# A change to a kernel

A Trainium2 kernel in raw Bass for eight cores. Each change is traced through the code before it is run; then its result is given, and at the end why.

## The inputs

The reference program's inputs, by name, type and shape, before any split over the cores:

~~~text
L0_attn_hidden_states: float32 [8, 2048, 1024]
L0_attn_ln1_g: float32 [1024]
L0_attn_ln1_b: float32 [1024]
L0_attn_ln2_g: float32 [1024]
L0_attn_ln2_b: float32 [1024]
L0_attn_q_U: float32 [1024, 16, 48]
L0_attn_q_V: float32 [16, 48, 64]
L0_attn_q_b: float32 [16, 64]
L0_attn_k_U: float32 [1024, 16, 48]
L0_attn_k_V: float32 [16, 48, 64]
L0_attn_k_b: float32 [16, 64]
L0_attn_v_U: float32 [1024, 16, 48]
L0_attn_v_V: float32 [16, 48, 64]
L0_attn_v_b: float32 [16, 64]
L0_attn_out_U: float32 [1024, 768]
L0_attn_out_V: float32 [768, 1024]
L0_attn_out_b: float32 [1024]
L0_attn_fc1_U: float32 [1024, 512]
L0_attn_fc1_V: float32 [512, 4096]
L0_attn_fc1_b: float32 [4096]
L0_attn_fc2_U: float32 [4096, 512]
L0_attn_fc2_V: float32 [512, 1024]
L0_attn_fc2_b: float32 [1024]
L0_ffn_W_r: float32 [1024, 1024]
L0_ffn_W_k: float32 [1024, 1024]
L0_ffn_W_v: float32 [1024, 1024]
L0_ffn_mu_r: float32 [1024]
L0_ffn_mu_k: float32 [1024]
~~~

## The kernel

This version passes the check below. Parts that the changes do not touch are left out, as marked.

~~~python
import numpy as np
from contextlib import ExitStack
import concourse.bass as bass
import concourse.mybir as mybir
from concourse.bass_utils import run_bass_kernel_spmd
F32 = mybir.dt.float32
BF16 = mybir.dt.bfloat16
AF = mybir.ActivationFunctionType
ALU = mybir.AluOpType
D = 1024
T = 2048
CH = 8
NH = 16
DH = 64
RQ = 48
HQ = 24
NM = 6
VC = 8 * (RQ + 1)
NP = 8
NB = 4
TB = 512
NT = 16
EPS = 1e-5
WTENSORS = ["wrT", "wkT", "wvT", "kUT", "qU", "vU", "qVTb", "kVT", "vVT", "qVP",
            "outU", "outV", "fc1U", "fc1V", "fc2U", "fc2V",
            "smalls", "bconsts", "outb_row", "fc2b_row"]
def _f32(a):
    a = np.asarray(a)
    assert a.dtype == np.float32, a.dtype
    return a
def feat_chunks(A):
    A = np.ascontiguousarray(_f32(A))
    C, X = A.shape
    return np.ascontiguousarray(A.reshape(C // 128, 128, X).transpose(1, 0, 2).reshape(128, -1))
def vec_cols(v):
    v = _f32(v).reshape(-1)
    return np.ascontiguousarray(v.reshape(-1, 128).T)
def first_pair(n):
    return 128 * n // (2 * RQ)
def pair_diag(blocks, width):
    P = np.zeros((128, NP * 128), np.float32)
    for h in range(NH):
        s, p = h % 2, h // 2
        P[64 * s:64 * s + 64, 128 * p + 64 * s:128 * p + 64 * s + width] = blocks[h]
    return P
def prep_host(inputs):
# ... lines 47 to 66 left out
    g["kVT"] = pair_diag([kV[h].T for h in range(NH)], RQ)
    g["qVTb"] = pair_diag([np.concatenate([qV[h].T, qb[h][:, None]], axis=1) for h in range(NH)],
                          RQ + 1)
    qVP = np.zeros((128, 2 * NM, 128), np.float32)
# ... lines 71 to 90 left out
    def add(name, arr):
        arr = _f32(arr)
        reg[name] = sum(c.shape[1] for c in cols)
        cols.append(arr)
# ... lines 95 to 108 left out
    def addb(name, arr):
        breg[name] = sum(c.shape[1] for c in bcols)
        bcols.append(_f32(arr))
    q = np.arange(128)
    addb("tri", (q[None, :] >= q[:, None]).astype(np.float32))
    addb("kb", vec_cols(kb.reshape(-1)))
    qbd = np.zeros((128, NH), np.float32)
# ... lines 116 to 143 left out
        self.add = sem(n + "_add")
class Ffn:
    pass
def build_program(host):
    nc = bass.Bass("TRN2", target_bir_lowering=False)
    es = ExitStack()
    def sem(name):
        return es.enter_context(nc.semaphore(name))
    x_in = nc.dram_tensor("x_in", [T, D], F32, kind="ExternalInput").ap()
    x_out = nc.dram_tensor("x_out", [T, D], F32, kind="ExternalOutput").ap()
    dram = {}
    for name in WTENSORS:
        dram[name] = nc.dram_tensor(name, list(host[name].shape), F32, kind="ExternalInput").ap()
    xs = nc.dram_tensor("xs", [T, D], F32, kind="Internal").ap()
# ... lines 158 to 160 left out
    K = 1024
    def place(name, cols, dtype, off):
        n = cols * (4 if dtype == F32 else 2)
        assert off + n <= room, (name, off, n, room)
        return nc.alloc_sbuf_tensor_at(name, [128, cols], dtype, offset=off)
    o = base
    def const(name, cols, dtype):
        nonlocal o
        t = place(name, cols, dtype, o)
        o = (o + cols * (4 if dtype == F32 else 2) + 31) // 32 * 32
        return t
    csts = const("csts", host["smalls"].shape[1], F32)
    bcst = const("bcst", host["bconsts"].shape[1], BF16)
    bo_bc = const("bo_bc", D, F32)
    fb_bc = const("fb_bc", D, F32)
    ident = const("ident", 128, BF16)
    st6 = const("st6", 48, F32)
    mvA, rsA, nmA = const("mvA", 32, F32), const("rsA", 16, F32), const("nmA", 16, F32)
    mvB, vvB, sdB = const("mvB", 32, F32), const("vvB", 32, F32), const("sdB", 32, F32)
    rzB, nnB = const("rzB", 32, F32), const("nnB", 32, F32)
    sdA, sdC, sdD = const("sdA", 16, F32), const("sdC", 16, F32), const("sdD", 16, F32)
    mvC, rsC, nmC = const("mvC", 32, F32), const("rsC", 16, F32), const("nmC", 16, F32)
# ... lines 183 to 185 left out
    WB = [const("WB%d" % i, CH * 8, BF16) for i in range(2)]
# ... lines 187 to 189 left out
    R = o
    def at(name, cols, dtype, kb):
        return place(name, cols, dtype, R + int(kb * K))
    X = at("X", NT * D, F32, 0)
# ... lines 194 to 204 left out
    QK = [at("QK%d" % i, 2 * T, BF16, (24, 32, 128, 176)[i]) for i in range(4)]
    QS = [at("QS%d" % j, 2 * TB, BF16, 144 + 2 * j) for j in range(NB)]
    CN = [at("CN%d" % b, 6 * TB, BF16, (40, 48, 56, 160)[b]) for b in range(NB)]
# ... lines 208 to 211 left out
    VA = [at("VA%d" % i, NT * 512, BF16, 88 + 16 * i) for i in range(2)]
# ... lines 213 to 216 left out
    AT = [at("AT%d" % i, 1024, BF16, 152 + 2 * i) for i in range(4)]
# ... lines 218 to 224 left out
    S = [at("S%d" % t, D, F32, kb) for t, kb in enumerate(
# ... lines 226 to 232 left out
    HM = [at("HM%d" % i, 1024, BF16, (8, 10, 80, 82)[i]) for i in range(4)]
# ... lines 234 to 253 left out
    with ExitStack() as ps:
        DB = [ps.enter_context(nc.psum_tensor("db%d" % i, [128, 2 * TB], F32)) for i in range(4)]
    with ExitStack() as ps:
        PT = [ps.enter_context(nc.psum_tensor("pt%d" % i, [128, 4 * TB], BF16)) for i in range(4)]
    with ExitStack() as ps:
        SD = ps.enter_context(nc.psum_tensor("sd", [128, 5 * TB], F32))
        CT = ps.enter_context(nc.psum_tensor("ct", [128, TB], F32))
        UB = [ps.enter_context(nc.psum_tensor("ub%d" % i, [128, TB], F32)) for i in range(2)]
    def scol(name, j=0):
        off = sreg[name] + j
        return csts[:, off:off + 1]
    nc.const_aps.register(F32, 0.0, scol("zero"))
    nc.const_aps.register(F32, 1.0, scol("one"))
    def bsl(name, j0, n):
        off = breg[name] + j0
        return bcst[:, off:off + n]
    def c3(t, n=TB):
        return t[:, :].rearrange("p (c t) -> p c t", t=n)
    def rows4(ap, b):
        return ap[TB * b:TB * (b + 1), :].rearrange("(k p) d -> p k d", p=128)
# ... lines 274 to 285 left out
    d_pk = [sem("d_pk%d" % b) for b in range(NB)]
    d_s = d_ku + d_qU + [sem("d_s%d" % t) for t in range(7, NT)]
    reloaded = [48 if t < 7 else 16 for t in range(NT)]
    d_acc = [sem("d_acc%d" % b) for b in range(NB)]
    d_f1U, d_f2V = sem("d_f1U"), sem("d_f2V")
# ... lines 291 to 296 left out
    def pe_k(pe, F, f, b, p):
        if p == 0:
            pe.wait_ge(F.xk, b + 1)
        if b:
            pe.wait_ge(F.sig if p % 2 == 0 else F.kv, 4 * (b - 1) + 3 + p // 2)
        for h in range(2):
            dk = 2 * p + h
            for c in range(CH):
                m = pe.matmul(DB[p][:, TB * h:TB * (h + 1)], f.wk(c, dk),
                              f.XK[:, TB * c:TB * (c + 1)], start=c == 0, stop=c == CH - 1)
        m.then_inc(F.k, 1)
    def pe_r(pe, F, f, b, t):
# ... lines 309 to 314 left out
        XR = f.XR[b % 2]
# ... lines 316 to 321 left out
    def pe_v(pe, F, f, b, t):
        if t == 0:
            pe.wait_ge(F.sq, 4 * b + 4)
        if t >= 2:
            pe.wait_ge(F.kv, 4 * b + t - 1)
        for c in range(CH):
            for h in range(2):
                m = pe.matmul(DB[2 * t % 4 + 1][:, TB * h:TB * (h + 1)],
                              f.KA[:, TB * c + 128 * t:TB * c + 128 * (t + 1)],
                              f.wv(c)[:, TB * h:TB * (h + 1)], start=c == 0, stop=c == CH - 1)
        m.then_inc(F.v, 1)
    def act_relu(act, F, f, b, p):
        n = 4 * b + p
        if n >= 2:
            act.wait_ge(F.sq, n - 1)
        act.activation(f.krl[p % 2][:, :], DB[p][:, :], AF.Relu)._wait_ge(F.k, n + 1).then_inc(F.relu, 1)
    def act_sig(act, F, f, b, t):
        n = 4 * b + t
        if n >= 2:
            act.wait_ge(F.kv, n - 1)
        act.activation(f.rt[t % 2][:, :], DB[2 * t % 4][:, :],
                       AF.Sigmoid)._wait_ge(F.r, n + 1).then_inc(F.sig, 1)
    def dve_sq(dve, F, f, b, p):
        kr = f.krl[p % 2][:, :]
        dve.tensor_tensor(f.KA[:, 2 * TB * p:2 * TB * (p + 1)], kr, kr,
                          ALU.mult)._wait_ge(F.relu, 4 * b + p + 1).then_inc(F.sq, 1)
    def dve_kv(dve, F, f, b, t):
        n, k = 4 * b + t, len(f.tt)
        if n >= k:
            dve.wait_ge(F.add, n - k + 1)
        dve.wait_ge(F.sig, n + 1)
        dve.scalar_tensor_tensor(f.tt[n % k][:, :], DB[2 * t % 4 + 1][:, :], 0.5, f.rt[t % 2][:, :],
                                 ALU.mult, ALU.mult)._wait_ge(F.v, n + 1).then_inc(F.kv, 1)
    def pool_add(pool, F, f, b, t):
        xt = f.x(4 * b + t)
        pool.tensor_tensor(xt, xt, f.tt[(4 * b + t) % len(f.tt)][:, :],
                           ALU.add)._wait_ge(F.kv, 4 * b + t + 1).then_inc(F.add, 1)
    def dve_bn(dve, F, xt, mv, n, slot):
        for k in range(2):
            dve.bn_stats(st6[:, 12 * slot + 6 * k:12 * slot + 6 * k + 6],
                         xt[:, TB * k:TB * (k + 1)]).then_inc(F.bn, 1)
        F.bn_n += 2
        dve.bn_aggr(mv, st6[:, 12 * slot:12 * slot + 12])._wait_ge(F.bn, F.bn_n).then_inc(F.ag, 1)
        F.ag_n += 1
    def act_sd(act, F, mv, sd, t0, t1, ag):
        mv3 = mv[:, :].rearrange("p (t s) -> p t s", s=2)
        act.activation(sd[:, t0:t1], mv3[:, t0:t1, 1], AF.Sqrt, bias=scol("eps"),
                       scale=1.0)._wait_ge(F.ag, ag).then_inc(F.sd, 1)
    def dve_rs(dve, F, mv, sd, rs, nm, t0, t1):
        mv3 = mv[:, :].rearrange("p (t s) -> p t s", s=2)
        F.rs_n += 1
        dve.reciprocal(rs[:, t0:t1], sd[:, t0:t1])._wait_ge(F.sd, F.rs_n).then_inc(F.rs, 1)
        dve.scalar_tensor_tensor(nm[:, t0:t1], mv3[:, t0:t1, 0], -1.0, rs[:, t0:t1], ALU.mult,
                                 ALU.mult)._wait_ge(F.rs, F.rs_n).then_inc(F.nm, 1)
    for F in (F0, F3):
        F.bn_n = F.ag_n = F.rs_n = 0
    MIX = 21
    def dve_mix_k(dve, F, f, b, kv=None):
        m0 = MIX * b
        Z, XK, XR = c3(f.zT[b % 2]), c3(f.XK), c3(f.XR[b % 2])
# ... lines 382 to 395 left out
        for c in range(CH):
            m = dve.tensor_scalar(XK[:, c, :], XR[:, c, :], scol("muk", c), None, ALU.mult)
            m.then_inc(F.mx, 1)
            if c == 0:
# ... lines 400 to 404 left out
    def dve_mix_r(dve, F, f, b, kv=None):
        m0 = MIX * b + 12
        Z, XR = c3(f.zT[b % 2]), c3(f.XR[b % 2])
        h0 = halo[b % 2][:, :].rearrange("p (c o) -> p c o", o=1)
        for c in range(CH):
            dve.tensor_scalar(XR[:, c, :], XR[:, c, :], scol("mur", c), None,
                              ALU.mult).then_inc(F.mx, 1)
        if kv:
            dve_kv(dve, F, f, b - 1, kv)
# ... lines 414 to 418 left out
    def group(kind, b):
        return groups.index((kind, b))
    t_id, t_z, t_pe, t_ev = sem("t_id"), sem("t_z"), sem("t_pe"), sem("t_ev")
    b_vv, b_sd, b_rz, b_nz, b_aff = sem("b_vv"), sem("b_sd"), sem("b_rz"), sem("b_nz"), sem("b_aff")
    def dve_stats_a(dve, b, k):
        t = 4 * b + k
        if b == 0:
            dve.wait_ge(d_x[k], 16)
        elif k == 0:
            dve.wait_ge(d_x[3 + b], 16)
        dve_bn(dve, F0, f0.x(t), mvA[:, 2 * t:2 * t + 2], t, k)
    def act_sd_a(act, b, k=None):
        if b == 0:
            act_sd(act, F0, mvA, sdA, k, k + 1, k + 1)
        else:
            act_sd(act, F0, mvA, sdA, 4 * b, 4 * b + 4, 4 * (group("A", b) + 2))
    def dve_rs_a(dve, b, k=None):
        if b == 0:
            dve_rs(dve, F0, mvA, sdA, rsA, nmA, k, k + 1)
        else:
            dve_rs(dve, F0, mvA, sdA, rsA, nmA, 4 * b, 4 * b + 4)
    def two(t, b):
        return t[:, :].rearrange("p (k t) -> p k t", k=2)[:, :, 4 * b:4 * b + 4]
    def dve_stats_b(dve, b, k):
        t = 4 * b + k
        dve.wait_ge(F0.add, t + 1)
        dve_bn(dve, F0, f0.x(t), mvB[:, 2 * t:2 * t + 2], t, k)
        if k == 3:
            var = mvB[:, :].rearrange("p (t s) -> p t s", s=2)[:, 4 * b:4 * b + 4, 1]
            dve.tensor_scalar(vvB[:, 4 * b:4 * b + 4], var, 1.0, EPS, ALU.mult,
                              ALU.add)._wait_ge(F0.ag, F0.ag_n).then_inc(b_vv, 1)
            dve.tensor_scalar(vvB[:, 16 + 4 * b:20 + 4 * b], var, 1.0 + EPS, EPS * EPS, ALU.mult,
                              ALU.add).then_inc(b_vv, 1)
    def act_sd_b(act, b):
        act.activation(two(sdB, b), two(vvB, b), AF.Sqrt)._wait_ge(b_vv, 2 * b + 2).then_inc(b_sd, 1)
    def dve_rs_b(dve, b):
        mean = mvB[:, :].rearrange("p (t s) -> p t s", s=2)[:, 4 * b:4 * b + 4, 0]
        dve.reciprocal(two(rzB, b), two(sdB, b))._wait_ge(b_sd, b + 1).then_inc(b_rz, 1)
        dve.scalar_tensor_tensor(two(nnB, b), mean.unsqueeze(1).to_broadcast([128, 2, 4]), -1.0,
                                 two(rzB, b), ALU.mult, ALU.mult)._wait_ge(b_rz, b + 1).then_inc(b_nz, 1)
    def dve_aff1(dve, b):
        for k in range(4):
            dve.wait_ge(d_tr[k], 16 * (group("B", b) + 1))
        for c in range(CH):
            m = dve.tensor_scalar(x1T[b][:, TB * c:TB * (c + 1)], x1T[b][:, TB * c:TB * (c + 1)],
                                  scol("g1", c), scol("b1", c), ALU.mult, ALU.add)
        m.then_inc(b_aff, 1)
    def act_z0(act, k):
        act.activation(zt[k][:, :], f0.x(k), AF.Identity, bias=nmA[:, k:k + 1],
                       scale=rsA[:, k:k + 1])._wait_ge(F0.nm, k + 1).then_inc(t_z, 1)
    def pe_t0(pe, k):
        for c in range(CH):
            m = pe.transpose(PT[k][:, 128 * c:128 * (c + 1)], zt[k][:, 128 * c:128 * (c + 1)],
                             ident[:, :])
            if c == 0:
                m._wait_ge(t_z, k + 1)
        m.then_inc(t_pe, 1)
    def dve_t0(dve, k):
        dve.tensor_copy(c3(f0.zT[0])[:, :, 128 * k:128 * (k + 1)],
                        PT[k][:, 0:1024].rearrange("p (c t) -> p c t", t=128))._wait_ge(
                            t_pe, k + 1).then_inc(t_ev, 1)
    def act_z(act, kind, b, ks):
        g = group(kind, b)
        rs, nm, t0 = (rsA, nmA, 0) if kind == "A" else (rzB, nnB, 16)
        for k in ks:
            t = 4 * b + k
# ... lines 485 to 494 left out
    def sp_tr(sp, kind, b):
        g = group(kind, b)
        dst = c3(f0.zT[b % 2] if kind == "A" else x1T[b])
        if kind == "A" and b >= 2:
            sp.wait_ge(F0.xr, b - 1)
        if kind == "B" and b:
            sp.wait_ge(d_sp[b // 2 if b == 1 else b - 2], 16)
            sp.wait_ge(F0.z, 4 * group("B", 1 if b == 3 else 0) + 4)
        for k in range(4):
            sp.wait_ge(F0.z, 4 * g + k + 1)
            sp.dma_start_transpose(dst[:, :, 128 * k:128 * (k + 1)], zt[k][:, :]).then_inc(d_tr[k], 16)
    def sp_spill(sp, b):
        sp.wait_ge(F0.add, 4 * b + 4)
        sp.dma_start(rows4(xs, b), X[:, 4 * D * b:4 * D * (b + 1)].rearrange(
            "p (k d) -> p k d", d=D)).then_inc(d_sp[b], 16)
    def sp_x(sp, b):
        sp.dma_start(X[:, 4 * D * b:4 * D * (b + 1)].rearrange("p (k d) -> p k d", d=D),
                     rows4(x_in, b)).then_inc(d_x[3 + b], 16)
# ... lines 513 to 526 left out
    def pe_phase0(pe):
# ... lines 528 to 534 left out
        for b in range(NB):
# ... lines 536 to 548 left out
            for t in range(4):
                if b == NB - 1 and t == 1:
                    pe.wait_ge(u_ev, len(early))
                pe_v(pe, F0, f0, b, t)
    def act_phase0(act):
# ... lines 554 to 656 left out
    STEPS = 20
    def step_of(p, j, n):
        return STEPS * p + j * (j + 1) + n
    early = [("G", 0), ("G", 1), ("kb",), ("Wk", 0, 0), ("Wk", 0, 1), ("cc",)] + [
        ("Wk", p, h) for p in range(1, 4) for h in range(2)]
    prelude = [("K", 0, 0), ("Q", 0, 0)] + [("V", 0, t) for t in range(4)]
    slots = [[] for _ in range(STEPS * NP)]
    RATIO = (1.4, 1.18, 1.15, 1.15, 1.1, 1.09, 1.05, 0.97)
    def block_units(j):
        return [("K", 0, j), ("Q", 0, j)] + [("V", 0, t) for t in range(4 * j, 4 * j + 4)]
    def matmuls(u):
        return {"Q": CH, "K": CH, "V": CH, "W": 6, "ob": 6, "bo": 6, "fb": 4}.get(u[0], 1)
    def cost(u):
        return {"V": 392, "Wk": 512, "A": 512, "ob": 400, "bo": 512, "fb": 800}.get(u[0], 512) + 6.0
    def room(g, ratio):
        j = [j for j in range(NB) if g % STEPS >= j * (j + 1)][-1]
        n = g % STEPS - j * (j + 1)
        cols = 1024 if n < 2 * j else 896 if n == 2 * j else 384
        return ratio * (4 * cols + 210.0) - (2 * cols + 500.0)
    def fill(jobs, first, last, ratio):
        long, short = ([x for x in jobs if (matmuls(x[2]) == 1) == k] for k in (False, True))
        left, cur, i = 0.0, None, 0
        for g in range(first, last + 1):
            left += room(g, ratio(g))
            tail = min([x for x in short if x[0] <= g], key=lambda x: x[1], default=None)
            if tail and left < cost(tail[2]) and g < tail[1]:
                tail = None
            if tail:
                left -= cost(tail[2])
            while left > 0 or (cur and due <= g) or any(x[1] <= g for x in long):
                if cur is None:
                    ready = [x for x in long if x[0] <= g]
                    if not ready:
# ... lines 690 to 700 left out
                if i == matmuls(cur):
                    assert g <= due, (cur, g, due)
                    cur = None
            if tail:
                assert g <= tail[1], (tail, g)
                short.remove(tail)
                slots[g].append((tail[2], 0, 1))
        assert not long and not short and cur is None, (long, short, cur)
    def chunk_jobs(m):
        since = (0, 11, STEPS, 2 * STEPS, 3 * STEPS, 4 * STEPS)[m]
        first = (0, 1, 2, 4, 5, 6)[m]
        return [(since, step_of(first, j, 0) - 3, (kind, m, j)) for j in range(NB) for kind in "KQ"]
# ... lines 713 to 715 left out
    jobs = [j for m in range(1, NM) for j in chunk_jobs(m)]
    jobs += [(STEPS + 2 * (2 * p + h - 8), STEPS + 2 * (2 * p + h - 8) + 3, ("Wk", p, h))
             for p in range(4, 8) for h in range(2)]
    jobs += [(STEPS * 2, step_of(4, t // 4, 0) - 4, ("V", 1, t)) for t in range(NT)]
    merge = [("A", jc, h) for jc in range(6) for h in range(2)] + [("ob",), ("bo", 0), ("bo", 1), ("fb",)]
    since = {"A": STEPS * 4 + 14, "ob": STEPS * 5 + 18, "bo": STEPS * 6 + 5, "fb": STEPS * 6 + 6}
    for i, u in enumerate(merge):
        g = since[u[0]] + (2 * i if u[0] == "A" else 2 * u[1] if u[0] == "bo" else 0)
        jobs.append((g, g + {"A": 6, "ob": 5, "bo": 8}.get(u[0], 12), u))
    jobs += [(STEPS * 6 + 10, STEPS * 8 - 2, ("W", hc, h)) for hc in range(6) for h in range(2)]
    fill(jobs, 11, STEPS * 8 - 2, lambda g: RATIO[g // STEPS])
    unit_no, unit_bank, unit_prev = {}, {}, {}
    starts = [(u, True, True) for u in early + prelude] + [
        (u, i == 0, n == matmuls(u)) for s in slots for u, i, n in s]
    on_bank, opened = [None, None], None
    own = {("K", 0, 0): 0, ("Q", 0, 0): 1}
    for u, first, last in starts:
# ... lines 733 to 735 left out
        if first:
            if opened is not None:
                k = 1 - unit_bank[opened]
            else:
# ... lines 740 to 744 left out
        if last:
            unit_no[u] = len(unit_no)
            if opened == u:
                opened = None
    NU = len(unit_no)
    u_pe, u_ev = sem("u_pe"), sem("u_ev")
    a_qk, a_exp, a_msk, a_av = sem("a_qk"), sem("a_exp"), sem("a_msk"), sem("a_av")
    c_tr, c_rc, c_mu, c_n = sem("c_tr"), sem("c_rc"), sem("c_mu"), sem("c_n")
    v_one, v_kb, v_b, v_w, v_sc = sem("v_one"), sem("v_kb"), sem("v_b"), sem("v_w"), sem("v_sc")
    f_b2, f_g2 = sem("f_b2"), sem("f_g2")
    def unit_psum(u):
        return SD[:, TB * own[u]:TB * (own[u] + 1)] if u in own else UB[unit_bank[u]]
    def done(*u):
        return unit_no[u] + 1
    def merged_for(n):
        return (1, 2, 3, 5, 6, 7)[n]
    def pe_unit(pe, u, i0=0, i1=None):
        g, n = unit_no[u], matmuls(u)
        if i1 is None:
            i1 = n
        bank, kind = unit_psum(u), u[0]
        if i0 == 0:
            if u in own:
                pe.wait_ge(F0.sig, 15)
            elif unit_prev[u]:
                pe.wait_ge(u_ev, done(*unit_prev[u]))
            elif g == 0:
                pe.wait_ge(F0.relu, 16)
# ... lines 773 to 793 left out
        elif kind == "Wk":
            p = u[1]
            if u[2] == 0:
                pe.wait_ge(d_ku[p % 4], 16 * (p // 4 + 1))
                if p == 0:
                    pe.wait_ge(u_ev, done("G", 1))
            for i in range(4):
                c = 4 * u[2] + i
                m = pe.matmul(bank[:, 128 * i:128 * (i + 1)], kUT[p][:, 128 * c:128 * (c + 1)],
                              Gs[:, 128 * p:128 * (p + 1)], start=True, stop=True)
        elif kind in ("Q", "K"):
# ... lines 805 to 807 left out
            if kind == "K":
                if j == 0 and i0 == 0:
                    pe.wait_ge(u_ev, done("Wk", merged_for(n_), 1))
                w, step, w0 = Wk[n_ // 3], 384, 128 * (n_ % 3)
            else:
# ... lines 813 to 845 left out
        elif kind == "fb":
# ... lines 847 to 849 left out
            for pc in range(i0, i1):
                for c in range(CH):
                    for i, part in enumerate((b2hi, b2lo)):
                        m = pe.matmul(bank[:, pc:pc + 1],
                                      f1U[:, 512 * c + 128 * pc:512 * c + 128 * (pc + 1)],
                                      part[:, c:c + 1], start=c == 0 and i == 0,
                                      stop=c == CH - 1 and i == 1)
        elif kind == "bo":
            if u[1] == 0 and i0 == 0:
                pe.wait_ge(d_oV, 96)
                pe.wait_ge(u_ev, done("ob"))
            for jc in range(i0, i1):
                for o in (0, 64):
# ... lines 863 to 873 left out
    def dve_unit(dve, u):
# ... lines 875 to 895 left out
        elif kind in ("Q", "K"):
# ... lines 897 to 901 left out
            else:
                if n == 0 and j == 0:
                    dve.wait_ge(u_ev, done("kb"))
                m = dve.tensor_scalar(QS[j][:, TB:2 * TB], bank[:, :], kbq[:, n:n + 1], None, ALU.add)
        elif kind == "V":
            if u[2] == 0:
# ... lines 908 to 922 left out
        elif kind == "fb":
            m = dve.tensor_copy(pbias[:, :], bank[:, 0:4])
        elif kind == "bo":
            if u[1] == 0:
                dve.wait_ge(d_bconst, 48)
            sl = bo_bc[:, TB * u[1]:TB * (u[1] + 1)]
            m = dve.tensor_tensor(sl, bank[:, :], sl, ALU.add)
        else:
            m = dve.tensor_copy(Wo[:, D * u[1] + TB * u[2]:D * u[1] + TB * (u[2] + 1)], bank[:, :])
        m._wait_ge(u_pe, g + 1).then_inc(u_ev, 1)
        if kind == "fb":
            for c in range(CH):
                sl = f1U[:, 512 * c:512 * (c + 1)]
                m = dve.tensor_scalar(sl, sl, scol("g2", c), None, ALU.mult)
            m.then_inc(f_g2, 1)
    def dve_beta(dve, g):
        dve.wait_ge(u_ev, done("Wk", 4 * g + 3, 1))
        v4 = vU[:, CH * VC * g:CH * VC * (g + 1)].rearrange("p (c h e) -> p c h e", h=8, e=RQ + 1)
        dve.tensor_copy(v4[:, :, :, RQ], WB[g][:, :].rearrange("p (c h) -> p c h", h=8))._wait_ge(
            d_vU[g], 64 if g else 16).then_inc(v_b, 1)
    def va4(g, j):
        return VA[g][:, 2048 * j:2048 * (j + 1)].rearrange("p (t e) -> p t e", e=32)
    def act_w(act, g, j):
        v4 = va4(g, j)[:, :, HQ]
        act.activation(v4, v4, AF.Exp, scale=0.125)._wait_ge(
            u_ev, done("V", g, 4 * j + 3)).then_inc(v_w, 1)
    def dve_w(dve, g, j, i):
        v4 = va4(g, j)[:, 32 * i:32 * (i + 1), :]
        dve.tensor_tensor(v4[:, :, 0:HQ], v4[:, :, 0:HQ],
                          v4[:, :, HQ:HQ + 1].to_broadcast([128, 32, HQ]),
                          ALU.mult)._wait_ge(v_w, 4 * g + j + 1).then_inc(v_sc, 1)
    def dve_b2(dve):
        b2 = csts[:, sreg["b2"]:sreg["b2"] + CH]
        dve.tensor_copy(b2hi[:, :], b2).then_inc(f_b2, 1)
        dve.tensor_tensor(b2t[:, :], b2, b2hi[:, :], ALU.subtract)._wait_ge(f_b2, 1).then_inc(f_b2, 1)
        dve.tensor_copy(b2lo[:, :], b2t[:, :])._wait_ge(f_b2, 2).then_inc(f_b2, 1)
    def tile_no(p, j, i):
        return 40 * p + 2 * j * (j + 1) + i
    def diag(j, i):
        return max(0, i - 4 * j)
    def sd_bank(q, s):
        return (2 * q + s) % 5
    def split(q):
        return q % 2 == 1 or q % 5 == 2
# ... lines 967 to 971 left out
    NEXP = n
# ... lines 973 to 1007 left out
    def dve_mask(dve, p, j, i):
        d = i - 4 * j
        if d >= 0:
            sl = c3(AT[tile_no(p, j, i) % 4])[:, :, 128 * d:128 * (d + 1)]
            dve.tensor_tensor(sl, sl, bsl("tri", 0, 128).unsqueeze(1).to_broadcast([128, 2, 128]),
                              ALU.mult)._wait_ge(a_exp, exps[tile_no(p, j, i), 1]).then_inc(a_msk, 1)
    def pe_av(pe, p, j, i):
        q, off, k = tile_no(p, j, i), 128 * diag(j, i), 4 * p + j
# ... lines 1016 to 1032 left out
    def quarters(t):
        return t[:, :].rearrange("p (c q) -> p c q", q=32)
    def dve_inv(dve, k):
        dve.transpose(ctt[k % 2][:, :], CT[:, :])._wait_ge(
            a_av, tile_no(k // 4, k % 4, 4 * (k % 4) + 3) + 1).then_inc(c_tr, 1)
        dve.reciprocal(rq[k % 2][:, :], quarters(ctt[k % 2])[:, :, HQ])._wait_ge(
            c_tr, k + 1).then_inc(c_rc, 1)
    def dve_norm(dve, k):
        p, j = k // 4, k % 4
        dve.tensor_tensor(quarters(cb[k % 2]), quarters(ctt[k % 2]),
                          rq[k % 2][:, :].unsqueeze(2).to_broadcast([128, TB // 32, 32]),
                          ALU.mult)._wait_ge(c_rc, k + 1).then_inc(c_mu, 1)
        if k == 1:
            dve.wait_ge(d_sp[3], 16)
        if p:
            dve.wait_ge(d_pk[j], 16 * packs(p))
        dve.transpose(cs[j][:, :], cb[k % 2][:, :])._wait_ge(c_mu, k + 1).then_inc(c_n, 1)
    last_step = [step_of(k // 4, k % 4, 2 * (k % 4) + 1) for k in range(32)]
    def pieces(p):
        out = []
        for q in range(4):
            r0 = 96 * p + HQ * q
            n = min(HQ, 128 - r0 % 128)
            out.append((q, 0, r0, n))
            if n < HQ:
                out.append((q, n, r0 + n, HQ - n))
        return out
    def packs(p):
        return sum(len(pieces(i)) for i in range(p))
    def sp_pack(sp, k):
        p, j = k // 4, k % 4
        sp.wait_ge(c_n, k + 1)
        for q, i, r, n in pieces(p):
            sp.dma_start(CN[j][r % 128:r % 128 + n, TB * (r // 128):TB * (r // 128 + 1)],
                         cs[j][32 * q + i:32 * q + i + n, :]).then_inc(d_pk[j], 16)
    def head_rows(n):
        out, r = [], 128 * n
        while r < 128 * (n + 1):
            k = min(RQ - r % RQ, 128 * (n + 1) - r)
            out.append((r // RQ, r % RQ, r % 128, k))
            r += k
        return out
    def moves(n):
        return sum(len(head_rows(i)) for i in range(n))
    def sp_shift(sp, n, j):
        sp.wait_ge(u_ev, max(done("Q", n, j), done("K", n, j)))
        if n == 0 and j == 0:
            for b in (1, 2):
                sp.wait_ge(d_sp[b], 16)
                sp.wait_ge(F0.z, 4 * group("B", b) + 4)
        if n == 2 and j == 0:
            sp.wait_ge(F0.add, 16)
        if n >= 3 and j == 0:
            sp.wait_ge(a_qk, 40 * (head_rows(n)[-1][0] // 2 - 3))
        for h, i, r, k in head_rows(n):
            q0 = 64 * (h % 2) + i
            sp.dma_start(
                QK[h // 2 % 4][q0:q0 + k, :].rearrange("p (a t) -> p a t", a=2)[:, :, TB * j:TB * (j + 1)],
                QS[j][r:r + k, :].rearrange("p (a t) -> p a t", a=2)).then_inc(d_sh[j], 16)
    def sp_phase1(sp):
        for g in range(STEPS * NP + NORM):
            for u, i0, i1 in slots[g] if g < STEPS * NP else []:
                if u[0] == "Q" and i1 == CH:
                    sp_shift(sp, u[1], u[2])
            for k in range(32):
                if last_step[k] + NORM == g:
                    sp_pack(sp, k)
    INV, NORM = 1, 2
    HS = {STEPS * 6 + 12 + 9 * t // 4: t for t in range(12)}
    def steps():
        for p in range(NP):
            for j in range(NB):
                for n in range(2 * (j + 1)):
                    yield p, j, n
    def pe_phase1(pe):
        for u in prelude:
            pe_unit(pe, u)
        before = None
        for p, j, n in steps():
            pe_qk(pe, p, j, 2 * n)
            pe_qk(pe, p, j, 2 * n + 1)
            for u, i0, i1 in slots[step_of(p, j, n)]:
                pe_unit(pe, u, i0, i1)
            if before:
                pe_av(pe, before[0], before[1], 2 * before[2])
                pe_av(pe, before[0], before[1], 2 * before[2] + 1)
            before = (p, j, n)
        pe_av(pe, before[0], before[1], 2 * before[2])
        pe_av(pe, before[0], before[1], 2 * before[2] + 1)
    v_end = {u[1:]: g for g, s in enumerate(slots) for u, i0, i1 in s if u[0] == "V" and i1 == CH}
    def weighed(g, lag):
        return [(u[0], u[1] // 4) for u, e in v_end.items() if u[1] % 4 == 3 and e + lag[u[0]] == g]
    def act_phase1(act):
        for p, j, n in steps():
            g = step_of(p, j, n)
            for v in weighed(g, (1, 99999)):
                act_w(act, *v)
            act_exp(act, p, j, 2 * n)
            act_exp(act, p, j, 2 * n + 1)
            for v in weighed(g, (99999, 1)):
                act_w(act, *v)
    def dve_ends(dve, g):
        for k in range(32):
            if last_step[k] + INV == g:
                dve_inv(dve, k)
    def dve_norms(dve, g):
        for k in range(32):
            if last_step[k] + NORM == g:
                dve_norm(dve, k)
    v_first = min(g for g, s in enumerate(slots) for u, i0, i1 in s if u[:2] == ("V", 1))
    def dve_phase1(dve):
        for p, j, n in steps():
            g = step_of(p, j, n)
            for u, i0, i1 in slots[g]:
                if i1 == matmuls(u):
                    dve_unit(dve, u)
            dve_ends(dve, g)
            for v in ([(0, 0)] if g == 0 else weighed(g, (1, 99999))):
                dve_w(dve, *v, 0)
                dve_w(dve, *v, 1)
            if g == v_first - 1:
                dve_beta(dve, 1)
            if g == 3:
                dve_aff1(dve, NB - 1)
            dve_mask(dve, p, j, 2 * n)
            dve_mask(dve, p, j, 2 * n + 1)
            for i in range(2):
                for v in weighed(g, (99999, 2 + i)):
                    dve_w(dve, *v, i)
            dve_norms(dve, g)
            if g in HS:
                dve_hs(dve, HS[g])
        for g in range(STEPS * NP, STEPS * NP + NORM):
            dve_ends(dve, g)
            dve_norms(dve, g)
    def pool_kut(pool, p):
        pool.dma_start(kUT[p][:, :], dram["kUT"][:, D * p:D * (p + 1)]).then_inc(d_ku[p % 4], 16)
    def pool_qu(pool, n):
        if n >= 3:
            pool.wait_ge(u_pe, done("Q", n - 3, NB - 1))
        pool.dma_start(qU[n % 3][:, :], dram["qU"][:, 1024 * n:1024 * (n + 1)]).then_inc(d_qU[n % 3], 16)
    def pool_vu(pool, g, i=None):
        w0, n = CH * VC * g, CH * VC
        sl = slice(w0, w0 + n) if i is None else slice(w0 + n // 4 * i, w0 + n // 4 * (i + 1))
        pool.dma_start(vU[:, sl], dram["vU"][:, sl]).then_inc(d_vU[g], 16)
    def act_va(act, g):
        act.wait_ge(d_bconst, 16)
        v4 = VA[g][:, :].rearrange("p (t e) -> p t e", e=32)
        act.activation(v4[:, :, HQ:32],
                       bsl("vpad", 0, 32 - HQ).unsqueeze(1).to_broadcast([128, 256, 32 - HQ]),
                       AF.Identity)._wait_ge(F0.r if g == 0 else F0.v, 16).then_inc(v_one, 1)
    def pool_phase0(pool):
        pool.wait_ge(d_x[1], 16)
        for p in range(4):
            pool.dma_start(wk0[:, 2048 * p:2048 * (p + 1)],
                           dram["wkT"][:, 2048 * p:2048 * (p + 1)]).then_inc(d_wk[p], 16)
        for i in range(2):
            pool.dma_start(wr0[:, 4096 * i:4096 * (i + 1)],
                           dram["wrT"][:, 4096 * i:4096 * (i + 1)]).then_inc(d_wr, 16)
        pool.dma_start(X[:, 4 * D:8 * D].rearrange("p (k d) -> p k d", d=D),
                       rows4(x_in, 1)).then_inc(d_x[4], 16)
        for i in range(2):
            pool.dma_start(wv0[:, 4096 * i:4096 * (i + 1)],
                           dram["wvT"][:, 4096 * i:4096 * (i + 1)]).then_inc(d_wv, 16)
        pool.dma_start(bcst[:, :], dram["bconsts"]).then_inc(d_bconst, 16)
        for b in range(NB):
            for t in range(4):
                if b == 2 and t == 0:
                    pool.wait_ge(F0.r, 12)
                    for k in range(4):
                        pool.wait_ge(d_tr[k], 16 * (group("A", 3) + 1))
                    pool.dma_start(qVTb[:, :], dram["qVTb"]).then_inc(d_hV, 16)
                    pool.dma_start(kVT[:, :], dram["kVT"]).then_inc(d_hV, 16)
                    pool.dma_start(qVP[:, :], dram["qVP"]).then_inc(d_hV, 16)
                    pool_kut(pool, 0)
                    pool_kut(pool, 1)
                if b == 3 and t == 0:
                    pool.wait_ge(F0.xr, 4)
                    pool_kut(pool, 2)
                    pool_kut(pool, 3)
                    pool.wait_ge(d_bconst, 16)
                    pool.tensor_copy(kbB[:, :].rearrange("p (g e) -> p g e", e=128),
                                     bsl("kb", 0, NP).unsqueeze(2).to_broadcast(
                                         [128, NP, 128])).then_inc(v_kb, 1)
# ... lines 1217 to 1220 left out
                    pool_qu(pool, 0)
                if b < NB - 1 and t == 0:
                    pool.wait_ge(F0.xk, b + 2)
                pool_add(pool, F0, f0, b, t)
    def pool_at(pool, p, i):
        pool.wait_ge(a_qk, 40 * p + i)
    def pool_f1v(pool, q, i):
        pool.dma_start(f1V[q][:, 1024 * i:1024 * (i + 1)],
                       dram["fc1V"][:, 4096 * q + 1024 * i:4096 * q + 1024 * (i + 1)]).then_inc(d_f1V[q], 16)
    def pool_phase1(pool):
        pool.wait_ge(F0.add, 16)
        for k in range(4):
            pool.wait_ge(d_tr[k], 16 * (group("B", NB - 1) + 1))
        pool.dma_start(rows4(xs, NB - 1), X[:, 4 * D * (NB - 1):4 * D * NB].rearrange(
            "p (k d) -> p k d", d=D)).then_inc(d_sp[NB - 1], 16)
        for n in (1, 2):
            pool_at(pool, 0, 4 + 8 * (n - 1))
            pool_qu(pool, n)
        for p in range(4, 8):
            pool_at(pool, 0, 18 + 4 * (p - 4))
            pool_kut(pool, p)
        for i in range(4):
            pool_at(pool, 1, 4 + 6 * i)
            pool_vu(pool, 1, i)
        pool_at(pool, 1, 30)
        pool.dma_start(bo_bc[:, :], dram["outb_row"].partition_broadcast(128)).then_inc(d_bconst, 16)
        pool.dma_start(fb_bc[:, :], dram["fc2b_row"].partition_broadcast(128)).then_inc(d_bconst, 16)
        for n in range(3, NM):
            pool_qu(pool, n)
            if n == 4:
                pool.wait_ge(u_pe, done("Wk", 7, 1))
                pool.dma_start(vVT[:, :], dram["vVT"]).then_inc(d_hV, 16)
        pool.wait_ge(a_av, 160)
        for i in range(6):
            pool_at(pool, 4, 4 + 2 * i)
            pool.dma_start(oU[:, 1024 * i:1024 * (i + 1)],
                           dram["outU"][:, 1024 * i:1024 * (i + 1)]).then_inc(d_oU, 16)
        for jc in range(2):
            pool_at(pool, 4, 16 + 2 * jc)
            pool.dma_start(oVp[jc][:, :], dram["outV"][:, D * jc:D * (jc + 1)]).then_inc(d_oV, 16)
        for i in range(4):
            pool_at(pool, 4, 20 + 2 * i)
            pool.dma_start(f1U[:, 1024 * i:1024 * (i + 1)],
                           dram["fc1U"][:, 1024 * i:1024 * (i + 1)]).then_inc(d_f1U, 16)
        pool.wait_ge(u_pe, done("Q", NM - 1, 0))
        for jc in range(2, 6):
            pool_at(pool, 5, 2 * jc)
            pool.dma_start(oVp[jc][:, :], dram["outV"][:, D * jc:D * (jc + 1)]).then_inc(d_oV, 16)
        pool.wait_ge(u_pe, done("Q", NM - 1, NB - 1))
        for t in range(NT - 1):
            pool_at(pool, 6, 16 + 2 * t) if t < 12 else pool_at(pool, 7, 2 * (t - 12))
            pool_reload(pool, t)
        for q in range(2):
            for i in range(4):
                pool_at(pool, 7, 6 + 8 * q + 2 * i)
                pool_f1v(pool, q, i)
    o_hs, o_pe, o_h, o_z = sem("o_hs"), sem("o_pe"), sem("o_h"), sem("o_z")
    o_bn, o_ag, o_sd, o_rs, o_nm = sem("o_bn"), sem("o_ag"), sem("o_sd"), sem("o_rs"), sem("o_nm")
    m_f, m_p1, m_h, m_g, m_a = sem("m_f"), sem("m_p1"), sem("m_h"), sem("m_g"), sem("m_a")
    m_p2a, m_p2d, m_op, m_o, m_fb = sem("m_p2a"), sem("m_p2d"), sem("m_op"), sem("m_o"), sem("m_fb")
    first_jobs = ([("OP", t) for t in range(8)] + [("F", 0, 0), ("F", 0, 1)]
                  + [("OP", t) for t in range(8, 12)] + [("F", 1, 0), ("F", 1, 1)]
                  + [("OP", t) for t in range(12, 16)] + [("F", 2, 0), ("F", 2, 1)])
    def mlp_jobs():
        for b in range(NB):
            yield ("H", b, 0)
            yield ("H", b, 1)
            if b:
                yield ("O", b - 1, 0)
                yield ("O", b - 1, 1)
            for i in range(16):
                yield ("A", b, i)
                if i + 2 < 16:
                    if b and i in (1, 2):
                        yield ("O", b - 1, i + 1)
                    yield ("H", b, i + 2)
            if b == 0:
                yield ("F", 3, 0)
                yield ("F", 3, 1)
    job_db, job_prev, in_db = {}, {}, [None] * 4
    for n, u in enumerate(first_jobs):
        job_db[u], job_prev[u] = n % 4, in_db[n % 4]
        in_db[n % 4] = u
    n = 0
    acc_prev = in_db[2:4]
    for u in mlp_jobs():
        if u[0] != "A":
            job_db[u], job_prev[u] = n % 2, in_db[n % 2]
            in_db[n % 2] = u
            n += 1
    for t in range(4):
        u = ("O", NB - 1, t)
        job_db[u], job_prev[u] = 2 + t % 2, ("O", NB - 1, t - 2) if t >= 2 else None
    def job_out(u):
        if u[0] == "OP":
            return o_h, u[1] + 1
        if u[0] == "F":
            return m_p1, 2 * u[1] + u[2] + 1
        if u[0] == "H":
            return m_g, 2 * (16 * u[1] + u[2] + 1)
        return m_o, 4 * u[1] + u[2] + 1
    def pe_job(pe, u):
        if job_prev[u]:
            pe.wait_ge(*job_out(job_prev[u]))
        elif u[0] == "OP":
            if u[1] < 3:
                pe.wait_ge(a_exp, NEXP)
            if u[1] == 2:
                pe.wait_ge(c_tr, 32)
            if u[1] == 3:
                pe.wait_ge(u_ev, NU)
        bank, kind = DB[job_db[u]], u[0]
        if kind == "OP":
# ... lines 1334 to 1337 left out
            if t == 0:
                pe.wait_ge(u_ev, NU)
            for i in range(6):
                for h in range(2):
                    m = pe.matmul(bank[:, TB * h:TB * (h + 1)],
                                  CN[b][:, TB * i + 128 * (t % 4):TB * i + 128 * (t % 4 + 1)],
                                  Wo[:, D * i + TB * h:D * i + TB * (h + 1)],
                                  start=i == 0, stop=i == 5)
            m.then_inc(o_pe, 1)
        elif kind == "F":
            b = u[1]
# ... lines 1349 to 1423 left out
    def act_zu(act, n, wait, t, rs, nm):
        if n >= 4:
            act.wait_ge(d_tu[n % 4], 16 * (n // 4))
        elif n >= 2:
            act.wait_ge(c_n, 32)
        act.activation(zu[n % 4][:, :], S[t][:, :], AF.Identity, bias=nm[:, t:t + 1],
                       scale=rs[:, t:t + 1])._wait_ge(*wait).then_inc(o_z, 1)
    def act_p1(act, b, ks=(0, 1)):
        for k in ks:
            for h in range(2):
                pc = 2 * k + h
                m = act.activation(P1[b][:, TB * pc:TB * (pc + 1)],
                                   DB[job_db[("F", b, k)]][:, TB * h:TB * (h + 1)], AF.Identity,
                                   bias=pbias[:, pc:pc + 1], scale=1.0)
                if h == 0:
                    m._wait_ge(m_f, 2 * b + k + 1)
            m.then_inc(m_p1, 1)
    def act_gelu(act, b, i):
        n = 16 * b + i
        if n >= 4:
            act.wait_ge(m_a, n - 3)
        for e in range(2):
            m = act.activation(HM[i % 4][:, TB * e:TB * (e + 1)],
                               DB[job_db[("H", b, i)]][:, TB * e:TB * (e + 1)], AF.Gelu_apprx_tanh,
                               bias=scol("fc1b", 2 * i + e), scale=1.0).then_inc(m_g, 1)
            if e == 0:
                m._wait_ge(m_h, n + 1)
    def act_op_sd(act, t):
        act.activation(sdC[:, t:t + 1], mvC[:, 2 * t + 1:2 * t + 2], AF.Sqrt, bias=scol("eps"),
                       scale=1.0)._wait_ge(o_ag, t + 1).then_inc(o_sd, 1)
    def act_phase2(act):
        act_op_sd(act, 0)
        for t in range(NT):
            border = t in (7, 11, 15)
            if not border:
                act_op_sd(act, t + 1)
            if t == NT - 1:
                act_p1(act, 2, [0])
            act_zu(act, t, (o_nm, t + 1), t, rsC, nmC)
            if border:
                act_p1(act, t // 4 - 1, [1] if t == NT - 1 else [0, 1])
                if t + 1 < NT:
                    act_op_sd(act, t + 1)
        for b in range(NB):
            for i in range(16):
                act_gelu(act, b, i)
                if b == 3 and i == 4:
                    act_sd(act, F3, mvD, sdD, 0, 12, 12)
                if b == 3 and i in (6, 7, 8, 9):
                    act_zu(act, NT + i - 6, (F3.nm, 1), i - 6, rsD, nmD)
            act.activation(P2[:, 0:2 * TB], DB[2][:, :],
                           AF.Identity)._wait_ge(m_a, 16 * (b + 1)).then_inc(m_p2a, 1)
            if b == 0:
                act_p1(act, 3)
    def dve_hs(dve, t):
        if t == 0:
            dve.wait_ge(u_ev, done("bo", 1))
        dve.scalar_tensor_tensor(S[t][:, :], S[t][:, :], rzB[:, t:t + 1], bo_bc[:, :], ALU.mult,
                                 ALU.add)._wait_ge(d_s[t], reloaded[t]).then_inc(o_hs, 1)
    def dve_op(dve, t):
        dve.wait_ge(o_hs, t + 1)
        dve.scalar_tensor_tensor(S[t][:, :], DB[job_db[("OP", t)]][:, :], nnB[:, t:t + 1],
                                 S[t][:, :], ALU.add, ALU.add)._wait_ge(o_pe, t + 1).then_inc(o_h, 1)
        for k in range(2):
            dve.bn_stats(st6[:, 12 * (t % 4) + 6 * k:12 * (t % 4) + 6 * k + 6],
                         S[t][:, TB * k:TB * (k + 1)])._wait_ge(o_h, t + 1).then_inc(o_bn, 1)
        dve.bn_aggr(mvC[:, 2 * t:2 * t + 2], st6[:, 12 * (t % 4):12 * (t % 4) + 12])._wait_ge(
            o_bn, 2 * t + 2).then_inc(o_ag, 1)
    def dve_op_rs(dve, t):
        dve.reciprocal(rsC[:, t:t + 1], sdC[:, t:t + 1])._wait_ge(o_sd, t + 1).then_inc(o_rs, 1)
        dve.scalar_tensor_tensor(nmC[:, t:t + 1], mvC[:, 2 * t:2 * t + 1], -1.0, rsC[:, t:t + 1],
                                 ALU.mult, ALU.mult)._wait_ge(o_rs, t + 1).then_inc(o_nm, 1)
    def dve_out(dve, b, t):
        n = 4 * b + t
        dve.wait_ge(m_fb, n + 1)
        dve.tensor_tensor(S[n][:, :], DB[job_db[("O", b, t)]][:, :], S[n][:, :],
                          ALU.add)._wait_ge(m_op, n + 1).then_inc(m_o, 1)
    def dve_stats_d(dve, b):
        for t in range(4 * b, 4 * b + 4):
            dve.wait_ge(m_o, t + 1)
            dve_bn(dve, F3, S[t][:, :], mvD[:, 2 * t:2 * t + 2], t, t % 4)
    def dve_phase2(dve):
        for t in range(NT):
            dve_op(dve, t)
            if t and t not in (8, 12):
                dve_op_rs(dve, t - 1)
            if t in (7, 11, 15):
                dve_op_rs(dve, t)
            if t in (7, 11):
                for i in range(2):
                    dve_hs(dve, 12 + 2 * (t // 11) + i)
        for b in range(NB):
            if b:
                for t in range(4):
                    dve_out(dve, b - 1, t)
                dve_stats_d(dve, b - 1)
            if b == 3:
                dve_rs(dve, F3, mvD, sdD, rsD, nmD, 0, 12)
                for i in range(4):
                    dve.wait_ge(d_tu[i], 16 * 5)
                dve.wait_ge(m_h, 56)
                dve.memset(halo[0][:, :], 0.0).then_inc(F3.hz, 1)
                dve.wait_ge(F3.hz, 1)
                dve.wait_ge(m_a, 56)
                dve_mix_k(dve, F3, f3, 0)
                dve_mix_r(dve, F3, f3, 0)
            dve.tensor_copy(P2[:, 2 * TB:4 * TB], DB[3][:, :])._wait_ge(
                m_a, 16 * (b + 1)).then_inc(m_p2d, 1)
        for t in range(4):
            dve_out(dve, NB - 1, t)
            if t % 2 == 0:
                dve_sq(dve, F3, f3, 0, t // 2)
    F3.hz = sem("f3_hz")
    def pool_reload(pool, t):
        if t == 7:
            for j in range(NB):
                pool.wait_ge(d_sh[j], 16 * moves(NM))
        if t == 12:
            pool.wait_ge(u_ev, max(done("ob"), done("A", 5, 1)))
        if t == NT - 1:
            pool.wait_ge(u_pe, NU)
        pool.dma_start(S[t][:, :], xs[128 * t:128 * (t + 1), :]).then_inc(d_s[t], 16)
    def sp_zu(sp, n, dst):
        sp.wait_ge(o_z, n + 1)
        sp.dma_start_transpose(dst, zu[n % 4][:, :]).then_inc(d_tu[n % 4], 16)
    def sp_phase2(sp):
        for t in range(NT):
            if t % 4 == 0 and t >= 8:
                sp.wait_ge(m_f, 2 * (t // 4 - 2) + 2)
            if t == 0:
                sp.wait_ge(a_qk, 320)
            if t == 4:
                sp.wait_ge(a_av, 320)
            sp_zu(sp, t, c3(x2T[t // 4 % 2])[:, :, 128 * (t % 4):128 * (t % 4 + 1)])
        sp.wait_ge(m_h, 52)
        for k in range(4):
            sp_zu(sp, NT + k, c3(f3.zT[0])[:, :, 128 * k:128 * (k + 1)])
    def pool_acc(pool, b):
        for t in range(4 * b, 4 * b + 4):
            pool.wait_ge(o_z, t + 1)
            pool.dma_start(S[t][:, :], xs[128 * t:128 * (t + 1), :],
                           accum_op=ALU.add).then_inc(d_acc[b], 16)
    def pool_f2u(pool, q):
        if q == 0:
            pool.wait_ge(u_pe, NU)
        else:
            pool.wait_ge(o_pe, (0, 4, 8, 16)[q])
            for i in range(4):
                pool.wait_ge(d_tu[i], 16 * max(3, q + 1))
        for i in range(8):
            pool.dma_start(f2U[q][:, 512 * i:512 * (i + 1)],
                           dram["fc2U"][:, 4096 * q + 512 * i:4096 * q + 512 * (i + 1)]).then_inc(
                               d_f2U[q], 16)
    def pool_phase2(pool):
        pool_reload(pool, NT - 1)
        pool_f2u(pool, 0)
        pool_f2u(pool, 1)
        for i in range(4):
            pool_f1v(pool, 2, i)
        pool_f2u(pool, 2)
        pool.wait_ge(o_pe, 12)
        for i in range(4):
            pool_f1v(pool, 3, i)
        pool_f2u(pool, 3)
        for i in range(4):
            pool.dma_start(f2V[:, D * i:D * (i + 1)], dram["fc2V"][:, D * i:D * (i + 1)]).then_inc(d_f2V, 16)
# ... lines 1590 to 1604 left out
    def pe_v_last(pe):
        pe.wait_ge(F3.kv, 14)
        for h in range(2):
            for c in range(CH):
                m = pe.matmul(DB[3][:, TB * h:TB * (h + 1)],
                              f3.KA[:, TB * c + 384:TB * c + 512],
                              f3.wv(c)[:, TB * h:TB * (h + 1)], start=c == 0, stop=c == CH - 1)
            m.then_inc(e_v, 1)
    def dve_last(dve):
        for n in range(12, 15):
# ... lines 1615 to 1620 left out
            dve.scalar_tensor_tensor(tt[:, :], DB[2 * (n % 4) % 4 + 1][:, :], 0.5, f3.rt[n % 2][:, :],
                                     ALU.mult, ALU.mult)._wait_ge(F3.v, n + 1).then_inc(F3.kv, 1)
            dve.tensor_tensor(S[n][:, :], S[n][:, :], tt[:, :],
                              ALU.add)._wait_ge(F3.kv, n + 1).then_inc(e_add, 1)
        dve.wait_ge(F3.sig, 16)
        dve.wait_ge(e_add, 2)
        for h in range(2):
            sl = slice(TB * h, TB * (h + 1))
            dve.scalar_tensor_tensor(f3.tt[1][:, sl], DB[3][:, sl], 0.5, f3.rt[1][:, sl], ALU.mult,
                                     ALU.mult)._wait_ge(e_v, h + 1).then_inc(e_kv, 1)
            dve.tensor_tensor(S[15][:, sl], S[15][:, sl], f3.tt[1][:, sl],
                              ALU.add)._wait_ge(e_kv, h + 1).then_inc(e_add, 1)
# ... lines 1633 to 1676 left out
    def pool_phase3(pool):
        for b in range(NB - 1):
            for t in range(4):
                pool_add(pool, F3, f3, b, t)
# ... lines 1681 to 1703 left out
        def _(pe):
            pe_phase0(pe)
            pe_phase1(pe)
            pe_phase2(pe)
            pe_phase3(pe)
        @block.scalar
        def _(act):
            act.wait_ge(d_const, 16)
            act_phase0(act)
            act_phase1(act)
            act_phase2(act)
            act_phase3(act)
        @block.vector
        def _(dve):
            dve_phase0(dve)
            dve_phase1(dve)
            dve_phase2(dve)
            dve_phase3(dve)
        @block.gpsimd
        def _(pool):
            pool_phase0(pool)
            pool_phase1(pool)
            pool_phase2(pool)
            pool_phase3(pool)
        @block.sync
        def _(sp):
            sp_phase0(sp)
            sp_phase1(sp)
            sp_phase2(sp)
            sp_phase3(sp)
    es.close()
    return nc
def kernel(**inputs):
    host = prep_host(inputs)
    nc = build_program(host)
    x = _f32(inputs["L0_attn_hidden_states"])
    in_maps = []
    for c in range(8):
        m = {k: host[k] for k in WTENSORS}
        m["x_in"] = np.ascontiguousarray(x[c])
        in_maps.append(m)
    res = run_bass_kernel_spmd(nc, in_maps, core_ids=list(range(8)))
    return np.stack([np.asarray(res.results[c]["x_out"]) for c in range(8)], axis=0)
~~~

## The check

Each version is built for the chip and then run in the instruction-level simulator with its race detector on. The run must end, and the outputs must be finite and agree with the reference within bounds. A version can fail by a data race, a semaphore race, a deadlock, NaN or inf, wrong values, a read of memory that it has not written, or a refusal by the build. The simulator fills memory that was never written with NaN and refuses most reads of bytes that still belong to an earlier tile.

## Change 1, to the kernel above

~~~diff
--- before.py
+++ after.py
@@ -1098,7 +1098,6 @@
                 if last_step[k] + NORM == g:
                     sp_pack(sp, k)
     INV, NORM = 1, 2
-    HS = {STEPS * 6 + 12 + 9 * t // 4: t for t in range(12)}
     def steps():
         for p in range(NP):
             for j in range(NB):
@@ -1160,8 +1159,6 @@
                 for v in weighed(g, (99999, 2 + i)):
                     dve_w(dve, *v, i)
             dve_norms(dve, g)
-            if g in HS:
-                dve_hs(dve, HS[g])
         for g in range(STEPS * NP, STEPS * NP + NORM):
             dve_ends(dve, g)
             dve_norms(dve, g)
@@ -1270,11 +1267,13 @@
         for t in range(NT - 1):
             pool_at(pool, 6, 16 + 2 * t) if t < 12 else pool_at(pool, 7, 2 * (t - 12))
             pool_reload(pool, t)
-        for q in range(2):
-            for i in range(4):
-                pool_at(pool, 7, 6 + 8 * q + 2 * i)
-                pool_f1v(pool, q, i)
-    o_hs, o_pe, o_h, o_z = sem("o_hs"), sem("o_pe"), sem("o_h"), sem("o_z")
+        for i in range(8):
+            pool_at(pool, 7, 6 + i)
+            pool_f1v(pool, i // 4, i % 4)
+            pool_hs(pool, i)
+        for t in range(8, 12):
+            pool_hs(pool, t)
+    o_hs, o_ph, o_pe, o_h, o_z = sem("o_hs"), sem("o_ph"), sem("o_pe"), sem("o_h"), sem("o_z")
     o_bn, o_ag, o_sd, o_rs, o_nm = sem("o_bn"), sem("o_ag"), sem("o_sd"), sem("o_rs"), sem("o_nm")
     m_f, m_p1, m_h, m_g, m_a = sem("m_f"), sem("m_p1"), sem("m_h"), sem("m_g"), sem("m_a")
     m_p2a, m_p2d, m_op, m_o, m_fb = sem("m_p2a"), sem("m_p2d"), sem("m_op"), sem("m_o"), sem("m_fb")
@@ -1476,12 +1475,13 @@
             if b == 0:
                 act_p1(act, 3)
     def dve_hs(dve, t):
-        if t == 0:
-            dve.wait_ge(u_ev, done("bo", 1))
         dve.scalar_tensor_tensor(S[t][:, :], S[t][:, :], rzB[:, t:t + 1], bo_bc[:, :], ALU.mult,
                                  ALU.add)._wait_ge(d_s[t], reloaded[t]).then_inc(o_hs, 1)
     def dve_op(dve, t):
-        dve.wait_ge(o_hs, t + 1)
+        if t < 12:
+            dve.wait_ge(o_ph, t + 1)
+        else:
+            dve.wait_ge(o_hs, t - 11)
         dve.scalar_tensor_tensor(S[t][:, :], DB[job_db[("OP", t)]][:, :], nnB[:, t:t + 1],
                                  S[t][:, :], ALU.add, ALU.add)._wait_ge(o_pe, t + 1).then_inc(o_h, 1)
         for k in range(2):
@@ -1534,6 +1534,11 @@
             if t % 2 == 0:
                 dve_sq(dve, F3, f3, 0, t // 2)
     F3.hz = sem("f3_hz")
+    def pool_hs(pool, t):
+        if t == 0:
+            pool.wait_ge(u_ev, done("bo", 1))
+        pool.scalar_tensor_tensor(S[t][:, :], S[t][:, :], rzB[:, t:t + 1], bo_bc[:, :], ALU.mult,
+                                  ALU.add)._wait_ge(d_s[t], reloaded[t]).then_inc(o_ph, 1)
     def pool_reload(pool, t):
         if t == 7:
             for j in range(NB):
~~~

### Trace

1. The hunks in order:
 - The table `HS` is removed. It placed `dve_hs` for t = 0..11 in steps 132 to 156 of the vector queue.
 - Its use in `dve_phase1` is removed.
 - The end of `pool_phase1`: the eight `pool_f1v` DMAs get the pacing `pool_at(pool, 7, 6 + i)`, and each is followed by `pool_hs(pool, i)`. Then come `pool_hs` for 8..11 and a new semaphore `o_ph`.
 - `dve_hs` loses its wait on `u_ev`. `dve_op` waits on `o_ph` for t < 12, and on `o_hs` at `t - 11` otherwise.
 - New `pool_hs`: the same arithmetic on `S[t]`, `rzB` and `bo_bc`, issued on GpSimd.

2. Removed calls against remaining calls. `dve_phase2` still has `dve_hs(dve, 12 + 2 * (t // 11) + i)` at t = 7 and t = 11.
 - t = 7: 7 // 11 = 0, so tiles 12 and 13. t = 11: 11 // 11 = 1, so tiles 14 and 15.
 - Together with 0..7 from the first new loop and `range(8, 12)` from the second, every tile is scaled exactly once. No tile is missed or doubled.

3. Semaphore counts. `pool_hs` increments `o_ph` to 1 at tile 0, 7 at tile 6 and 12 at tile 11. `dve_op` waits for `t + 1`: 1, 7 and 12.
 - `dve_hs` now increments `o_hs` only for 12..15, giving 1..4. `dve_op(12)` waits for 12 - 11 = 1, and `dve_op(15)` for 4.
 - Each semaphore has one incrementing engine, in tile order, so no other mix of increments can meet a wait. Do the scalings of 12 and 13 come before `dve_op(12)` on the vector queue? Yes: they follow `dve_op(7)`, and 14 and 15 follow `dve_op(11)`.

4. Data that `pool_hs` reads. `S[t]` comes from `pool_reload`, whose DMA ends in `.then_inc(d_s[t], 16)`. The wait is `._wait_ge(d_s[t], reloaded[t])`.
 - Tile 0 uses `d_ku[0]`: `pool_kut` 0 and 4 give 32, the reload makes 48. Tile 4 uses `d_qU[0]`: `pool_qu` 0 and 3 give 32, the reload makes 48. Tile 11 has its own semaphore and needs 16.
 - The reload of tiles 0..14 is issued in the loop before the new one, so each wait has its DMA ahead of it in the queue. The wait demands the full count, which the Trainium skill's DMA page requires before data counts as landed.

5. Is `bo_bc` final? It is loaded by DMA and then rewritten in place by the units `("bo", 0)` and `("bo", 1)` on the vector engine. `pool_hs(0)` waits `u_ev >= done("bo", 1)`. Units are numbered in order of completion in the slots and evicted by one engine in that order, so this covers both halves. Later tiles follow on the same queue behind that wait.

6. Is `rzB` ordered for GpSimd? `dve_rs_b` writes it with `b_rz`, and the vector queue itself waits `b_rz >= b + 1` for `nnB`. The later `u_ev` increment comes behind that wait, so the edge reaches GpSimd transitively. The column is `t` below 16, the same half that `dve_hs` reads.

7. `dve_hs` lost the `u_ev` wait. The Trainium skill's vector page says the pipeline drain does not make a same-engine read-after-write safe, so a semaphore path is needed for `bo_bc`. Does one remain for tile 12? `dve_op(0)` does `dve.wait_ge(o_ph, t + 1)`, and `o_ph` reaches 1 only after GpSimd passed `u_ev >= done("bo", 1)`. All four remaining `dve_hs` calls come after `dve_op(7)`, so the edge is present.

8. `S[t]` between the engines. GpSimd writes it, and `o_ph` is attached to that instruction. The GPSIMD page says completion means the writes of all eight cores have landed. `dve_op` waits before its read and in-place write. The later accumulating DMA in `pool_acc` waits `o_z >= t + 1`, which lies behind `dve_op`, `o_nm` and `act_zu`.
 - On GpSimd itself `S[t]` is touched partition by partition by the same core, and consecutive `pool_hs` calls use different tiles.

9. `pool_f1v` pacing. Old thresholds: 286, 288, 290, 292, then 294, 296, 298, 300. New: 286..293. Chunk 4, the first of `f1V[1]`, may now start at 290 instead of 294.
 - Could 294..300 have freed memory? The placement of `f1V` is on omitted lines. Within pair 7 the score tiles read `QK[3]`; `QK[0..2]` are finished by 280. The `VA`, `AT`, `CN` and `oVp` tiles stay live to the end of the phase, so neither threshold frees them. The `W` units run from step 130 to 158, past both thresholds. None of these ends between 290 and 300; the even steps of two look like pacing.
 - Each later chunk also waits behind the preceding `pool_hs`, which only delays it.

10. Deadlock. Does GpSimd wait on something that needs its later work? `a_qk` up to 293, `u_ev` of `bo` and `d_s` of issued DMAs all come from phase 1 work that needs none of `f1V`. `pool_reload(15)` and `pool_f2u` follow as before. `dve_op(0)` waits on GpSimd, and GpSimd's `pool_hs` waits on nothing from `dve_op`. The reload of tile 12 waits on `ob` and `A` evictions, which are phase 1 units. `pe_job`'s omitted lines are not guessed at. No cycle shows.

11. Names. `pool_hs` and `o_ph` are locals of `build_program`, called only when the block bodies run at the end, after both are bound. `pool_reload` is already used this way.

12. Operand legality. GpSimd reads `S[t]` and `bo_bc` (fp32, SBUF) and a `[128, 1]` fp32 scalar, and writes SBUF. No PSUM operand is involved, which is the ban the Trainium skill states for that engine. Whether GpSimd accepts the fused `scalar_tensor_tensor` is not something the Trainium skill says; the printed code uses only `tensor_tensor` and `tensor_copy` there. This is the open risk and points to a build refusal if it fails.

13. Numerics. `S*rz + bo` is the same formula in fp32, and `nnB` is still added in `dve_op`. No value change follows.

14. Weighing. Counts, orders and coverage agree. The riskiest new access is GpSimd's in-place write of `S[t]` before the vector engine's read, closed by `dve.wait_ge(o_ph, t + 1)`. The remaining doubts are the fused instruction on GpSimd and the unseen place of `f1V[1]`. The forecast is a pass, with a build refusal as the likeliest alternative.

Verdict before the run: it passes the check (chance of passing: 62 in 100).

### Result

The version was refused by the build.

~~~text
ValueError: I-10331: Engine Pool is invalid for TensorScalarPtr instruction. Must be DVE. A scalar_tensor_tensor runs only on the Vector engine (DVE), and the compiler refuses the program. Use nc.vector.scalar_tensor_tensor
  line 1727, in build_program: @block.gpsimd
  line 1730, in _: pool_phase1(pool)
  line 1273, in pool_phase1: pool_hs(pool, i)
  line 1540, in pool_hs: pool.scalar_tensor_tensor(S[t][:, :], S[t][:, :], rzB[:, t:t + 1], bo_bc[:, :], ALU.mult,
~~~

## Trying a fix

Step 12 found this as its open risk: line 1540, `pool.scalar_tensor_tensor` in `pool_hs`, is the instruction that the message reserves for DVE. GpSimd can instead multiply and add through two `tensor_tensor` calls, with a counted wait between them.

~~~diff
--- before.py
+++ after.py
@@ -1480,5 +1480,5 @@
     def dve_op(dve, t):
         if t < 12:
-            dve.wait_ge(o_ph, t + 1)
+            dve.wait_ge(o_ph, 2 * t + 2)
         else:
             dve.wait_ge(o_hs, t - 11)
@@ -1538,6 +1538,8 @@
         if t == 0:
             pool.wait_ge(u_ev, done("bo", 1))
-        pool.scalar_tensor_tensor(S[t][:, :], S[t][:, :], rzB[:, t:t + 1], bo_bc[:, :], ALU.mult,
-                                  ALU.add)._wait_ge(d_s[t], reloaded[t]).then_inc(o_ph, 1)
+        pool.tensor_tensor(S[t][:, :], S[t][:, :], rzB[:, t:t + 1].to_broadcast([128, D]),
+                           ALU.mult)._wait_ge(d_s[t], reloaded[t]).then_inc(o_ph, 1)
+        pool.tensor_tensor(S[t][:, :], S[t][:, :], bo_bc[:, :],
+                           ALU.add)._wait_ge(o_ph, 2 * t + 1).then_inc(o_ph, 1)
     def pool_reload(pool, t):
         if t == 7:
~~~

`pool_add` already issues `tensor_tensor` on GpSimd. The product of tile t raises `o_ph` to 2t + 1, which the sum awaits; the sum makes 2t + 2, which `dve_op` awaits, so tile 11 needs 24. Both operands lie in SBUF and no tile or semaphore is added. The remaining risk is a fault hidden by the refusal, chiefly the earlier loads into `f1V[1]`, whose place is not printed. A pass is likelier. Chance of passing: 80 in 100.

The patched version passed the check.

The run confirms that the build accepts two `tensor_tensor` calls on GpSimd, and that the check finds neither race nor deadlock in counts up to 24; the patched version was not run on a chip. The patch cures the fault and keeps the change whole, including the new `pool_f1v` pacing. In exchange, each of tiles 0 to 11 takes two GpSimd instructions and one more wait. No other printed GpSimd call needs mending.

## Why change 1 failed

The build ties an instruction to the engines that can carry it, and it does so before any order of events exists: the call for tile 0 already stops it, so semaphore values and data play no part. The rule comes from the message. Before the change the same formula was accepted because `dve_hs` issued it on the vector queue.

On a chip. The build refuses this version, so no program exists and nothing reaches a chip.

The trace in hindsight. Step 12 named the deciding point as the open risk, and step 14 went wrong in its weighing: it still forecast a pass, so acceptance was assumed. The printed code gave a warning. Every other printed `scalar_tensor_tensor` stands under `dve`, while printed arithmetic on `pool` is a plain `tensor_tensor`. That is a strong hint; the rule itself is stated by the message.

Step 9 says that `QK[0..2]` are finished by 280. `a_qk` counts score tiles, 40 per pair, and pair 6 ends at 280, so that count stands. Its statement that the `VA` tiles stay live to the end of the phase is wrong for `VA[0]`: a group covers eight heads, and each `("V", 1, t)` unit, which fills `VA[1]`, is due by `step_of(4, t // 4, 0) - 4`, in time for its block of pair 4, so `VA[0]` serves pairs 0 to 3 and is finished long before 290. Its claim that none of the users it names ends there leaves the omitted placements open, so the doubt about the earlier pacing was not closed by it. The patched version keeps that pacing, and the check accepted it.

To carry over. When a change moves an instruction to another engine, check that this engine accepts that instruction at all, before tracing semaphores; `scalar_tensor_tensor` is refused on GpSimd, and plain `tensor_tensor` calls passed there.
